# A change to a kernel

A Trainium2 kernel in Tile for eight cores. Each change is traced through the code before it is run; then its result is given, and at the end why.

## The inputs

From the reference program:

~~~python
kernel_name = 'mk_early_fusion_d1_tok_img1024_r4_a8685e'
~~~

The reference program's inputs, by name, type and shape, before any split over the cores:

~~~text
x: bfloat16 [8, 256, 64, 2]
txt: bfloat16 [8, 512, 256]
L0_tok_log_dt: bfloat16 [256]
L0_tok_inv_A_real: bfloat16 [256, 64]
L0_tok_A_imag: bfloat16 [256, 64]
L0_tok_B_ri: bfloat16 [256, 64, 2]
L0_attn_Wq: bfloat16 [256, 1024]
L0_attn_Wk: bfloat16 [256, 256]
L0_attn_Wv: bfloat16 [256, 256]
L0_attn_Wo: bfloat16 [1024, 256]
L0_ffn_Wr: bfloat16 [256, 8]
L0_ffn_br: bfloat16 [8]
L0_ffn_W1: bfloat16 [8, 256, 512]
L0_ffn_b1: bfloat16 [8, 512]
L0_ffn_W2: bfloat16 [8, 512, 256]
L0_ffn_b2: bfloat16 [8, 256]
~~~

## The kernel

This version passes the check below.

~~~python
import numpy as np
import concourse.bass as bass
import concourse.tile as tile
from concourse import mybir
F32 = mybir.dt.float32
F16 = mybir.dt.float16
BF16 = mybir.dt.bfloat16
ACT = mybir.ActivationFunctionType
ALU = mybir.AluOpType
GROUPS = [list(range(8))]
EPS = 1e-5
NTXT = 512
NTOK = 256
L = 768
def input_shard_spec():
    c = ("core_a", "core_b", "hbm")
    return {
        "x": (None, c, None, None),
        "txt": (c, None, None),
        "L0_tok_log_dt": (c,),
        "L0_tok_inv_A_real": (c, None),
        "L0_tok_A_imag": (c, None),
        "L0_tok_B_ri": (c, None, None),
    }
def rope_table():
    inv = 1.0 / 10000.0 ** (np.arange(0, 64, 2, dtype=np.float64) / 64)
    f = np.arange(L, dtype=np.float64)[None, :] * inv[:, None]
    cos, sin = np.cos(f), np.sin(f)
    c64 = np.concatenate([cos, cos], 0)
    s64 = np.concatenate([-sin, sin], 0)
    return np.stack([np.tile(c64, (2, 1)), np.tile(s64, (2, 1))], 1).astype(np.float16)
def kernel(tc, ins, outs):
    nc = tc.nc
    out = outs[0]
    PS = bass.MemoryType.PSUM
    pe, dve, act, pool = nc.tensor, nc.vector, nc.scalar, nc.gpsimd
    cs_d = nc.inline_tensor(rope_table(), name="rope_cs")
    idb_d = nc.inline_tensor(np.eye(128, dtype=np.float32), name="ident_f32")
    with (
        tc.tile_pool(name="w", bufs=1) as wp,
        tc.tile_pool(name="wk", bufs=2) as wk,
        tc.tile_pool(name="pp", bufs=1) as pp,
        tc.tile_pool(name="sh", bufs=1) as sh_pool,
        tc.tile_pool(name="ps_s", bufs=2, space=PS) as ps_s,
        tc.tile_pool(name="ps_o", bufs=2, space=PS) as ps_o,
        tc.tile_pool(name="ps_m", bufs=2, space=PS) as ps_m,
    ):
        txt_sb = wp.tile([128, 4, 256], BF16, name="txt_sb")
        nc.sync.dma_start(txt_sb[:], ins["txt"][0].rearrange("(t p) d -> p t d", p=128))
        idf = wp.tile([128, 128], F32, name="idf")
        nc.scalar.dma_start(idf[:], idb_d[:])
        wqk = wp.tile([128, 2, 1280], BF16, name="wqk")
        nc.sync.dma_start(wqk[:, :, 1024:1280], ins["L0_attn_Wk"][:, :].rearrange("(k p) n -> p k n", p=128))
        wq_src = ins["L0_attn_Wq"][:, :].rearrange("(k p) (a s g d) -> p k a s g d", p=128, a=2, s=2, g=4)
        wq_dst = wqk[:, :, 0:1024].rearrange("p k (a g s d) -> p k a g s d", a=2, g=4, s=2)
        for a in range(2):
            for s in range(2):
                for k in range(2):
                    nc.sync.dma_start(wq_dst[:, k, a, :, s, :], wq_src[:, k, a, s])
        a32 = wp.tile([32, 2, 64], BF16, name="a32")
        b32 = wp.tile([32, 64, 2], BF16, name="b32")
        ldt = wp.tile([32, 1], BF16, name="ldt")
        nc.scalar.dma_start(ldt[:], ins["L0_tok_log_dt"][:].unsqueeze(1))
        nc.scalar.dma_start(a32[:, 0, :], ins["L0_tok_inv_A_real"][:, :])
        nc.sync.dma_start(a32[:, 1, :], ins["L0_tok_A_imag"][:, :])
        nc.sync.dma_start(b32[:], ins["L0_tok_B_ri"][:, :, :])
        xs = wp.tile([128, 2, 64, 2], BF16, name="xs")
        nc.sync.dma_start(
            xs[:], ins["x"][:, :, :, :].rearrange("c h n r -> (c h) (n r)").rearrange("(t p) f -> p t f", p=128)
            .rearrange("p t (n r) -> p t n r", r=2)
        )
        cs = wp.tile([128, 2, L], F16, name="cs")
        nc.sync.dma_start(cs[:], cs_d[:, :, :])
        wv = wp.tile([128, 2, 256], BF16, name="wv")
        nc.sync.dma_start(wv[:], ins["L0_attn_Wv"][:, :].rearrange("(k p) n -> p k n", p=128))
        wo = wp.tile([128, 8, 256], BF16, name="wo")
        nc.sync.dma_start(wo[:], ins["L0_attn_Wo"][:, :].rearrange("(k p) n -> p k n", p=128))
        wr = wp.tile([128, 2, 8], BF16, name="wr")
        nc.sync.dma_start(wr[:], ins["L0_ffn_Wr"][:, :].rearrange("(k p) n -> p k n", p=128))
        br = wp.tile([128, 8], BF16, name="br")
        nc.sync.dma_start(br[:], ins["L0_ffn_br"][:].partition_broadcast(128))
        b1r = wp.tile([32, 128], BF16, name="b1r")
        nc.sync.dma_start(b1r[:], ins["L0_ffn_b1"][:, :].rearrange("e (f p) -> (e f) p", p=128))
        b2s = wp.tile([8, 256], BF16, name="b2s")
        nc.sync.dma_start(b2s[:], ins["L0_ffn_b2"][:, :])
        w1 = wp.tile([128, 8, 2, 512], BF16, name="w1")
        w2 = wp.tile([128, 8, 4, 256], BF16, name="w2")
        for e0 in (0, 4):
            nc.sync.dma_start(w1[:, e0:e0 + 4], ins["L0_ffn_W1"][e0:e0 + 4].rearrange("e (k p) n -> p e k n", p=128))
            nc.sync.dma_start(w2[:, e0:e0 + 4], ins["L0_ffn_W2"][e0:e0 + 4].rearrange("e (k p) n -> p e k n", p=128))
        idh = wp.tile([128, 128], F16, name="idh")
        dve.tensor_copy(idh[:], idf[:])
        idb = wp.tile([128, 128], BF16, name="idb")
        dve.tensor_copy(idb[:], idf[:])
        wsw = wp.tile([128, 2, 1280], BF16, name="wsw")
        for kt in range(2):
            src = wqk[:, kt, :].rearrange("p (h s d) -> p h s d", s=2, d=32)
            dst = wsw[:, kt, :].rearrange("p (h s d) -> p h s d", s=2, d=32)
            for s in range(2):
                dve.tensor_copy(dst[:, :, s, :], src[:, :, 1 - s, :])
        xnT = wp.tile([128, 2, L], F16, name="xnT")
        qT = wp.tile([128, 8, L], F16, name="qT")
        kT = wp.tile([128, 2, L], F16, name="kT")
        vt = wp.tile([128, 6, 4, 65], F16, name="vt")
        dve.memset(vt[:, :, :, 64:65], 1.0)
        xtok = wp.tile([128, 2, 256], F32, name="xtok")
        def resid(t):
            return xtok[:, t, :] if t < 2 else txt_sb[:, t - 2, :]
        def layer_norm(srcs, dst, tag):
            n = len(srcs)
            mv = wk.tile([128, n, 2], F32, name="mv" + tag, tag="mv" + tag)
            for i, s in enumerate(srcs):
                st = wk.tile([128, 6], F32, name="st" + tag, tag="st")
                dve.bn_stats(st[:], s)
                dve.bn_aggr(mv[:, i, :], st[:])
            r = wk.tile([128, n], F32, name="rs" + tag, tag="rs" + tag)
            ve = wk.tile([128, n], F32, name="ve" + tag, tag="ve" + tag)
            dve.tensor_scalar(ve[:], mv[:, :, 1], EPS, None, op0=ALU.add)
            act.activation(r[:], ve[:], ACT.Ln)
            act.activation(r[:], r[:], ACT.Exp, scale=-0.5)
            nb = wk.tile([128, n], F32, name="nb" + tag, tag="nb" + tag)
            dve.scalar_tensor_tensor(nb[:], mv[:, :, 0], -1.0, r[:], op0=ALU.mult, op1=ALU.mult)
            for i, s in enumerate(srcs):
                if i % 2 == 0:
                    act.activation(dst[:, i, :], s, ACT.Identity, scale=r[:, i:i + 1], bias=nb[:, i:i + 1])
                else:
                    dve.tensor_scalar(dst[:, i, :], s, r[:, i:i + 1], nb[:, i:i + 1], op0=ALU.mult, op1=ALU.add)
        def transpose_x(xn, n, dstT, c0):
            pt = ps_m.tile([128, 2, n, 128], F16, name="pt", tag="m")
            for i in range(n):
                for k in range(2):
                    pe.transpose(pt[:, k, i, :], xn[:, i, k * 128:(k + 1) * 128], idh[:])
            act.activation(dstT[:, 0, c0:c0 + 128 * n], pt[:, 0].rearrange("p a b -> p (a b)"), ACT.Copy)
            dve.tensor_copy(dstT[:, 1, c0:c0 + 128 * n], pt[:, 1].rearrange("p a b -> p (a b)"))
        def qk_cols(w, j):
            return lambda k: w[:, k, j * 128:(j + 1) * 128]
        def project(j, c0, n, dst, add_eng):
            ps = ps_s.tile([128, 2, 512], F32, name="ps_q", tag="s")
            for v, w in enumerate((wqk, wsw)):
                cols = qk_cols(w, j)
                for k in range(2):
                    pe.matmul(ps[:, v, 0:n], cols(k), xnT[:, k, c0:c0 + n], start=k == 0, stop=k == 1)
            t = wk.tile([128, 2, 512], F16, name="t_rope", tag="t_rope", bufs=3)
            dve.tensor_tensor(t[:, :, 0:n], ps[:, :, 0:n], cs[:, :, c0:c0 + n], op=ALU.mult)
            add_eng.tensor_tensor(dst, t[:, 0, 0:n], t[:, 1, 0:n], op=ALU.add)
        def project_v(t):
            ps = ps_m.tile([128, 256], F32, name="ps_v", tag="m")
            for k in range(2):
                pe.matmul(ps[:], xnT[:, k, t * 128:(t + 1) * 128], wv[:, k, :], start=k == 0, stop=k == 1)
            dve.tensor_copy(vt[:, t, :, 0:64], ps[:].rearrange("p (v d) -> p v d", v=4))
        def scores(j, kt, c0, n, p):
            ps = ps_s.tile([128, 2, 512], F32, name="ps_s", tag="s")
            kp = j // 4
            for s in range(2):
                pe.matmul(ps[:, s, 0:n], kT[64 * s:64 * s + 64, kp, kt * 128:(kt + 1) * 128],
                          qT[64 * s:64 * s + 64, j, c0:c0 + n], start=True, stop=True)
            act.activation(p[:, :, 0:n], ps[:, :, 0:n], ACT.Exp, scale=0.125)
        rinv = wp.tile([128, 6, 16], F32, name="rinv")
        on = wp.tile([128, 6, 16, 64], F16, name="on")
        def values(j, kts, ptiles, t0, nt):
            kp, g = divmod(j, 4)
            for s in range(2):
                head = 8 * kp + 4 * s + g
                po = ps_o.tile([128, 4, 65], F32, name="po", tag="o")
                for i, kt in enumerate(kts):
                    for q in range(nt):
                        pe.matmul(po[:, q, :], ptiles[kt][:, s, q * 128:(q + 1) * 128], vt[:, kt, 2 * kp + s, :],
                                  start=i == 0 and q == 0, stop=i == len(kts) - 1, skip_group_check=True)
                r = rinv[:, t0:t0 + nt, head]
                dve.reciprocal(r, po[:, 0:nt, 64])
                dve.tensor_tensor(on[:, t0:t0 + nt, head, :], po[:, 0:nt, 0:64],
                                  r.unsqueeze(2).to_broadcast([128, nt, 64]), op=ALU.mult)
        h2 = wp.tile([128, 6, 256], F32, name="h2")
        def out_proj(t):
            pt = ps_m.tile([128, 8, 128], F16, name="pt_o", tag="m")
            flat = on[:, t].rearrange("p h d -> p (h d)")
            for i in range(8):
                pe.transpose(pt[:, i, :], flat[:, i * 128:(i + 1) * 128], idh[:])
            oT = wk.tile([128, 8, 128], F16, name="oT", tag="oT")
            dve.tensor_copy(oT[:], pt[:])
            ph = ps_m.tile([128, 256], F32, name="ps_h", tag="m")
            for i in range(8):
                pe.matmul(ph[:], oT[:, i, :], wo[:, i, :], start=i == 0, stop=i == 7)
            dve.tensor_tensor(h2[:, t, :], ph[:], resid(t), op=ALU.add)
        xn_txt = wk.tile([128, 4, 256], F16, name="xn_txt", tag="xn")
        layer_norm([txt_sb[:, i, :] for i in range(4)], xn_txt, "a")
        transpose_x(xn_txt, 4, xnT, NTOK)
        project(8, NTOK, NTXT, kT[:, 0, NTOK:L], dve)
        project(0, NTOK, NTXT, qT[:, 0, NTOK:L], dve)
        pr = ps_o.tile([128, 5, 16], F32, name="pr", tag="o")
        for hh in range(2):
            idc = idb[0:32, hh * 16:hh * 16 + 16]
            o = slice(hh * 64, hh * 64 + 64)
            pe.matmul(pr[o, 0, :], ldt[:].to_broadcast([32, 64]), idc, start=True, stop=True)
            pe.matmul(pr[o, 1, :], a32[:, 0, :], idc, start=True, stop=True)
            pe.matmul(pr[o, 2, :], a32[:, 1, :], idc, start=True, stop=True)
            pe.matmul(pr[o, 3, :], b32[:, :, 0], idc, start=True, stop=True)
            pe.matmul(pr[o, 4, :], b32[:, :, 1], idc, start=True, stop=True)
        pc = ps_m.tile([128, 2, 2, 64], F32, name="pc", tag="m")
        idv = idb[:].rearrange("p (c h j) -> p c h j", c=4, h=2)
        for hh in range(2):
            for r in range(2):
                for t in range(2):
                    pe.matmul(pc[hh * 64:hh * 64 + 64, r, t, :], xs[:, t, :, r], idv[:, :, hh, :], start=True, stop=True)
        dea = wk.tile([128, 2, 16], F32, name="dea", bufs=1)
        act.activation(dea[:], pr[:, 0:2, :], ACT.Exp)
        z = wk.tile([128, 2, 16], F32, name="z", bufs=1)
        dve.scalar_tensor_tensor(z[:, 0, :], dea[:, 1, :], -0.5, dea[:, 0, :], op0=ALU.mult, op1=ALU.mult)
        dve.scalar_tensor_tensor(z[:, 1, :], pr[:, 2, :], 0.5, dea[:, 0, :], op0=ALU.mult, op1=ALU.mult)
        zz = wk.tile([128, 2, 16], F32, name="zz", bufs=1)
        dve.tensor_tensor(zz[:], z[:], z[:], op=ALU.mult)
        s2 = wk.tile([128, 4, 16], F32, name="s2", bufs=1)
        dve.tensor_tensor(s2[:, 0, :], zz[:, 0, :], zz[:, 1, :], op=ALU.add)
        dve.tensor_scalar(s2[:, 3, :], s2[:, 0, :], -1.0, 1.0, op0=ALU.mult, op1=ALU.add)
        dve.scalar_tensor_tensor(s2[:, 1, :], z[:, 0, :], -2.0, s2[:, 0, :], op0=ALU.mult, op1=ALU.add)
        dve.tensor_scalar(s2[:, 1, :], s2[:, 1, :], 1.0, None, op0=ALU.add)
        dve.reciprocal(s2[:, 2, :], s2[:, 1, :])
        W = sh_pool.tile([128, 2, 65, 16], F32, name="W", offset=0)
        dve.memset(W[:, 0, 0, :], 1.0)
        dve.memset(W[:, 1, 0, :], 0.0)
        dve.tensor_tensor(W[:, 0, 1, :], s2[:, 3, :], s2[:, 2, :], op=ALU.mult)
        dve.scalar_tensor_tensor(W[:, 1, 1, :], z[:, 1, :], 2.0, s2[:, 2, :], op0=ALU.mult, op1=ALU.mult)
        T = sh_pool.tile([128, 2, 32, 16], F32, name="cT", offset=12416)
        U = sh_pool.tile([128, 2, 32, 16], F32, name="cU", offset=16512)
        def cmul(dr, di, a, b, shape, tag):
            m = shape[2]
            ar = a.to_broadcast(shape)
            Tv, Uv = T[:, :, 0:m, :], U[:, :, 0:m, :]
            dve.tensor_tensor(Tv, ar, b[:, 0:1].to_broadcast(shape), op=ALU.mult)
            dve.tensor_tensor(Uv, ar, b[:, 1:2].to_broadcast(shape), op=ALU.mult)
            dve.tensor_tensor(dr, Tv[:, 0], Uv[:, 1], op=ALU.subtract)
            dve.tensor_tensor(di, Tv[:, 1], Uv[:, 0], op=ALU.add)
        m = 1
        while m < 64:
            cmul(W[:, 0, m + 1:2 * m + 1, :], W[:, 1, m + 1:2 * m + 1, :],
                 W[:, :, 1:m + 1, :], W[:, :, m:m + 1, :], [128, 2, m, 16], "w")
            m *= 2
        E = wk.tile([128, 2, 4, 16], F32, name="E", bufs=1)
        dve.tensor_copy(E[:, :, 0, :], W[:, :, 0, :])
        dve.tensor_copy(E[:, :, 1, :], W[:, :, 64, :])
        cmul(E[:, 0, 2:3, :], E[:, 1, 2:3, :], E[:, :, 1:2, :], E[:, :, 1:2, :], [128, 2, 1, 16], "e")
        cmul(E[:, 0, 3:4, :], E[:, 1, 3:4, :], E[:, :, 1:2, :], E[:, :, 2:3, :], [128, 2, 1, 16], "e")
        Bs = wk.tile([128, 2, 1, 16], F32, name="Bs", bufs=1)
        dve.tensor_copy(Bs[:, :, 0, :], pr[:, 3:5, :])
        BE = wk.tile([128, 2, 4, 16], F32, name="BE", bufs=1)
        cmul(BE[:, 0], BE[:, 1], E[:], Bs[:], [128, 2, 4, 16], "b")
        C = wk.tile([128, 2, 8, 16], F32, name="C", bufs=1)
        act.activation(C[:], pc[:].rearrange("p r t (c j) -> p r (t c) j", j=16), ACT.Copy)
        G16 = sh_pool.tile([128, 2, 16, 4, 8], F16, name="G16", offset=20608)
        W16 = sh_pool.tile([128, 2, 16, 64], F16, name="W16", offset=8320)
        for r in range(2):
            act.activation(W16[:, r].rearrange("p j a -> p a j"), W[:, r, 0:64, :], ACT.Copy)
        for b in range(4):
            sh = [128, 2, 8, 16]
            Tv, Uv = T[:, :, 0:8, :], U[:, :, 0:8, :]
            dve.tensor_tensor(Tv, C[:], BE[:, 0:1, b:b + 1, :].to_broadcast(sh), op=ALU.mult)
            dve.tensor_tensor(Uv, C[:], BE[:, 1:2, b:b + 1, :].to_broadcast(sh), op=ALU.mult)
            gr = G16[:, 0, :, b, :].rearrange("p j c -> p c j")
            gi = G16[:, 1, :, b, :].rearrange("p j c -> p c j")
            dve.tensor_tensor(gr, Tv[:, 0], Uv[:, 1], op=ALU.subtract)
            dve.scalar_tensor_tensor(gi, Tv[:, 1], -1.0, Uv[:, 0], op0=ALU.mult, op1=ALU.subtract)
        snd = wp.tile([128, 8, 2, 32], F32, name="snd")
        rcv = wp.tile([128, 8, 2, 32], F32, name="rcv")
        kps = [ps_o.tile([128, 16, 2, 8], F32, name="kps%d" % hh, tag="o") for hh in range(2)]
        for j in range(16):
            for bh in range(2):
                for r in range(2):
                    for hh in range(2):
                        h = slice(hh * 64, hh * 64 + 64)
                        rhs = G16[h, r, j].rearrange("p (k b) c -> p k b c", b=2)[:, :, bh, :]
                        pe.matmul(kps[hh][bh * 64:bh * 64 + 64, j], W16[h, r, j, :], rhs, start=r == 0, stop=r == 1)
        for hh in range(2):
            act.activation(snd[:, :, :, hh * 16:hh * 16 + 16].rearrange("p c k j -> p j k c"), kps[hh][:], ACT.Copy, scale=2.0)
        with tc.collective(replica_groups=GROUPS, shared_outs=[rcv[:]], sems=1) as cc:
            inc = cc.remote_dma_broadcast_einops(
                rcv[:].rearrange("p c k h -> p c (k h)"), snd[:].rearrange("p c k h -> p c (k h)"),
                remote_sem=cc.sems[0], rearrange="R P S F -> S P R F")
            cc.wait_inc(cc.sems[0], inc, acquire=[rcv[:]])
        NP1 = 4
        P = {}
        TXTK = [2, 3, 4, 5]
        def p_tile(j, kt):
            return pp.tile([128, 2, 512], BF16, name="p_%d_%d" % (j, kt), tag="p", bufs=21)
        def first_phase(j):
            if j:
                project(j, NTOK, NTXT, qT[:, j, NTOK:L], pool)
            for kt in TXTK:
                P[j, kt] = p_tile(j, kt)
                scores(j, kt, NTOK, NTXT, P[j, kt])
        for t in range(2, 6):
            project_v(t)
        for j in range(NP1):
            first_phase(j)
        project(9, NTOK, NTXT, kT[:, 1, NTOK:L], dve)
        pt = ps_o.tile([128, 2, 256], F32, name="pt_tok", tag="o")
        rcl = wp.tile([128, 2, 8, 32], F32, name="rcl")
        dve.tensor_copy(rcl[:].rearrange("p k c h -> p c k h"), rcv[:])
        for t in range(2):
            for k in range(2):
                pe.transpose(pt[:, t, k * 128:(k + 1) * 128],
                             rcl[:, k, 4 * t:4 * t + 4, :].rearrange("p c h -> p (c h)"), idf[:])
        dve.tensor_copy(xtok[:], pt[:])
        xn_tok = wk.tile([128, 2, 256], F16, name="xn_tok", tag="xn")
        layer_norm([xtok[:, i, :] for i in range(2)], xn_tok, "b")
        transpose_x(xn_tok, 2, xnT, 0)
        for kp in range(2):
            project(8 + kp, 0, NTOK, kT[:, kp, 0:NTOK], dve)
        for t in range(2):
            project_v(t)
        def finish_pair(j):
            for kt in (0, 1):
                P[j, kt] = p_tile(j, kt)
                scores(j, kt, NTOK, NTXT, P[j, kt])
            values(j, TXTK + [0, 1], {kt: P[j, kt] for kt in range(6)}, 2, 4)
        for j in range(8):
            if j >= NP1:
                first_phase(j)
            else:
                pass
            finish_pair(j)
            project(j, 0, NTOK, qT[:, j, 0:NTOK], pool)
        def image_pair(j):
            pts = {}
            for kt in range(0, 6, 2):
                p = pp.tile([128, 2, 2, 256], BF16, name="pb", tag="p", bufs=21)
                ps = ps_s.tile([128, 2, 2, 256], F32, name="ps_b", tag="s")
                kp = j // 4
                for i in range(2):
                    for s in range(2):
                        pe.matmul(ps[:, s, i, :], kT[64 * s:64 * s + 64, kp, (kt + i) * 128:(kt + i + 1) * 128],
                                  qT[64 * s:64 * s + 64, j, 0:256], start=True, stop=True)
                act.activation(p[:], ps[:], ACT.Exp, scale=0.125)
                pts[kt] = p[:, :, 0, :]
                pts[kt + 1] = p[:, :, 1, :]
            values(j, list(range(6)), pts, 0, 2)
        pb1 = ps_m.tile([128, 32], F32, name="pb1", tag="m")
        pe.matmul(pb1[:], b1r[:], idb[0:32, 0:32], start=True, stop=True)
        b1T = wp.tile([128, 8, 4], F32, name="b1T")
        dve.tensor_copy(b1T[:].rearrange("p e f -> p (e f)"), pb1[:])
        x2T = wp.tile([128, 2, L], F16, name="x2T")
        gate = wp.tile([128, 6, 8], F32, name="gate")
        acc = h2
        def router(t0, nt):
            xn = wk.tile([128, 4, 256], F16, name="xn2", tag="xn2")
            layer_norm([h2[:, t0 + i, :] for i in range(nt)], xn, "c%d" % nt)
            transpose_x(xn, nt, x2T, t0 * 128)
            pl = ps_m.tile([128, 4, 8], F32, name="pl", tag="m")
            lg = wk.tile([128, 4, 8], F32, name="lg", tag="lg")
            m8 = wk.tile([128, 4, 8], F32, name="m8", tag="m8")
            for i in range(nt):
                for k in range(2):
                    pe.matmul(pl[:, i, :], x2T[:, k, (t0 + i) * 128:(t0 + i + 1) * 128], wr[:, k, :], start=k == 0, stop=k == 1)
            dve.tensor_tensor(lg[:, 0:nt], pl[:, 0:nt], br[:].unsqueeze(1).to_broadcast([128, nt, 8]), op=ALU.add)
            for i in range(nt):
                dve.max(m8[:, i, :], lg[:, i, :])
            sh = [128, nt, 8]
            keep = wk.tile([128, 4, 8], F32, name="keep", tag="keep")
            ex = wk.tile([128, 4, 8], F32, name="ex", tag="ex")
            dve.tensor_tensor(keep[:, 0:nt], lg[:, 0:nt], m8[:, 0:nt, 1:2].to_broadcast(sh), op=ALU.is_ge)
            dve.tensor_tensor(ex[:, 0:nt], lg[:, 0:nt], m8[:, 0:nt, 0:1].to_broadcast(sh), op=ALU.subtract)
            act.activation(ex[:, 0:nt], ex[:, 0:nt], ACT.Exp)
            dve.tensor_tensor(ex[:, 0:nt], ex[:, 0:nt], keep[:, 0:nt], op=ALU.mult)
            sm = wk.tile([128, 4], F32, name="sm", tag="sm")
            dve.reduce_sum(sm[:, 0:nt], ex[:, 0:nt], axis=mybir.AxisListType.X)
            dve.reciprocal(sm[:, 0:nt], sm[:, 0:nt])
            dve.tensor_tensor(gate[:, t0:t0 + nt, :], ex[:, 0:nt], sm[:, 0:nt].unsqueeze(2).to_broadcast(sh), op=ALU.mult)
            g16 = wk.tile([128, 4, 8], F16, name="g16", tag="g16")
            dve.tensor_copy(g16[:, 0:nt], gate[:, t0:t0 + nt, :])
            pg = ps_m.tile([8, 4, 128], F16, name="pg", tag="m")
            for i in range(nt):
                pe.transpose(pg[:, i, :], g16[:, i, :], idh[:])
            gT = wk.tile([8, 4, 128], F16, name="gT", tag="gT")
            dve.tensor_copy(gT[:, 0:nt], pg[:, 0:nt])
            for i in range(0, nt, 2):
                pa = ps_m.tile([128, 2, 256], F32, name="pa", tag="m")
                for q in range(2):
                    pe.matmul(pa[:, q, :], gT[:, i + q, :], b2s[:], start=True, stop=True)
                dve.tensor_tensor(acc[:, t0 + i:t0 + i + 2, :], pa[:], h2[:, t0 + i:t0 + i + 2, :], op=ALU.add)
        res = wp.tile([128, 6, 256], BF16, name="res")
        def experts(t0, nt):
            n = nt * 128
            for e in range(8):
                hT = wk.tile([128, 4, 512], F16, name="hT", tag="hT", bufs=2)
                for f in range(4):
                    ph = ps_m.tile([128, 512], F32, name="ph", tag="m")
                    for k in range(2):
                        pe.matmul(ph[:, 0:n], w1[:, e, k, f * 128:(f + 1) * 128], x2T[:, k, t0 * 128:t0 * 128 + n], start=k == 0, stop=k == 1)
                    dve.tensor_scalar(hT[:, f, 0:n], ph[:, 0:n], b1T[:, e, f:f + 1], 0.0, op0=ALU.add, op1=ALU.max)
                for i in range(0, nt, 2):
                    py = ps_o.tile([128, 2, 256], F32, name="py", tag="o")
                    for q in range(2):
                        for f in range(4):
                            pe.matmul(py[:, q, :], hT[:, f, (i + q) * 128:(i + q + 1) * 128], w2[:, e, f, :], start=f == 0, stop=f == 3)
                    for q in range(2):
                        t = t0 + i + q
                        dst = acc[:, t, :] if e < 7 else res[:, t, :]
                        dve.scalar_tensor_tensor(dst, py[:, q, :], gate[:, t, e:e + 1], acc[:, t, :], op0=ALU.mult, op1=ALU.add)
        land = [sh_pool.tile([128, 8, 512], BF16, name="land%d" % i, offset=8192 * i) for i in range(3)]
        def send(i):
            src = res[:, 2 * i:2 * i + 2, :].rearrange("p t d -> p (t d)")
            with tc.collective(replica_groups=GROUPS, shared_outs=[land[i][:]], sems=1) as cc:
                inc = cc.remote_dma_broadcast_einops(land[i][:], src, remote_sem=cc.sems[0], repeat="R p f -> S p R f")
                cc.wait_inc(cc.sems[0], inc, acquire=[land[i][:]])
            for q in range(2):
                t = 2 * i + q
                nc.sync.dma_start(out[:, t * 128:(t + 1) * 128, :].rearrange("c p d -> p c d"),
                                  land[i][:, :, q * 256:(q + 1) * 256])
        for t in range(2, 6):
            out_proj(t)
        router(2, 4)
        for j in range(8):
            image_pair(j)
        experts(2, 4)
        send(1)
        send(2)
        for t in range(2):
            out_proj(t)
        router(0, 2)
        experts(0, 2)
        send(0)
~~~

## The check

Each version is built for the chip and then run in the instruction-level simulator with its race detector on. The run must end, and the outputs must be finite and agree with the reference within bounds. A version can fail by a data race, a semaphore race, a deadlock, NaN or inf, wrong values, a read of memory that it has not written, or a refusal by the build. The simulator fills memory that was never written with NaN and refuses most reads of bytes that still belong to an earlier tile. Tile gives a tile its slot at its first write; tiles of one tag take their slots in the order in which the code first writes them, while other ready work may be reordered; a deadlock over slots is found when the kernel is built.

## Change 1, to the kernel above

~~~diff
--- before.py
+++ after.py
@@ -45,6 +45,7 @@
         tc.tile_pool(name="ps_o", bufs=2, space=PS) as ps_o,
         tc.tile_pool(name="ps_m", bufs=2, space=PS) as ps_m,
     ):
+        act.preload_act_table_set("natural_log_exp_and_others")
         txt_sb = wp.tile([128, 4, 256], BF16, name="txt_sb")
         nc.sync.dma_start(txt_sb[:], ins["txt"][0].rearrange("(t p) d -> p t d", p=128))
         idf = wp.tile([128, 128], F32, name="idf")
@@ -53,51 +54,48 @@
         nc.sync.dma_start(wqk[:, :, 1024:1280], ins["L0_attn_Wk"][:, :].rearrange("(k p) n -> p k n", p=128))
         wq_src = ins["L0_attn_Wq"][:, :].rearrange("(k p) (a s g d) -> p k a s g d", p=128, a=2, s=2, g=4)
         wq_dst = wqk[:, :, 0:1024].rearrange("p k (a g s d) -> p k a g s d", a=2, g=4, s=2)
-        for a in range(2):
+        def load_wq(a):
             for s in range(2):
                 for k in range(2):
                     nc.sync.dma_start(wq_dst[:, k, a, :, s, :], wq_src[:, k, a, s])
+        load_wq(0)
         a32 = wp.tile([32, 2, 64], BF16, name="a32")
         b32 = wp.tile([32, 64, 2], BF16, name="b32")
         ldt = wp.tile([32, 1], BF16, name="ldt")
         nc.scalar.dma_start(ldt[:], ins["L0_tok_log_dt"][:].unsqueeze(1))
         nc.scalar.dma_start(a32[:, 0, :], ins["L0_tok_inv_A_real"][:, :])
         nc.sync.dma_start(a32[:, 1, :], ins["L0_tok_A_imag"][:, :])
+        cs = wp.tile([128, 2, L], F16, name="cs")
+        nc.sync.dma_start(cs[:], cs_d[:, :, :])
         nc.sync.dma_start(b32[:], ins["L0_tok_B_ri"][:, :, :])
         xs = wp.tile([128, 2, 64, 2], BF16, name="xs")
         nc.sync.dma_start(
             xs[:], ins["x"][:, :, :, :].rearrange("c h n r -> (c h) (n r)").rearrange("(t p) f -> p t f", p=128)
             .rearrange("p t (n r) -> p t n r", r=2)
         )
-        cs = wp.tile([128, 2, L], F16, name="cs")
-        nc.sync.dma_start(cs[:], cs_d[:, :, :])
         wv = wp.tile([128, 2, 256], BF16, name="wv")
         nc.sync.dma_start(wv[:], ins["L0_attn_Wv"][:, :].rearrange("(k p) n -> p k n", p=128))
+        load_wq(1)
         wo = wp.tile([128, 8, 256], BF16, name="wo")
-        nc.sync.dma_start(wo[:], ins["L0_attn_Wo"][:, :].rearrange("(k p) n -> p k n", p=128))
         wr = wp.tile([128, 2, 8], BF16, name="wr")
-        nc.sync.dma_start(wr[:], ins["L0_ffn_Wr"][:, :].rearrange("(k p) n -> p k n", p=128))
         br = wp.tile([128, 8], BF16, name="br")
-        nc.sync.dma_start(br[:], ins["L0_ffn_br"][:].partition_broadcast(128))
         b1r = wp.tile([32, 128], BF16, name="b1r")
-        nc.sync.dma_start(b1r[:], ins["L0_ffn_b1"][:, :].rearrange("e (f p) -> (e f) p", p=128))
         b2s = wp.tile([8, 256], BF16, name="b2s")
-        nc.sync.dma_start(b2s[:], ins["L0_ffn_b2"][:, :])
         w1 = wp.tile([128, 8, 2, 512], BF16, name="w1")
         w2 = wp.tile([128, 8, 4, 256], BF16, name="w2")
-        for e0 in (0, 4):
-            nc.sync.dma_start(w1[:, e0:e0 + 4], ins["L0_ffn_W1"][e0:e0 + 4].rearrange("e (k p) n -> p e k n", p=128))
-            nc.sync.dma_start(w2[:, e0:e0 + 4], ins["L0_ffn_W2"][e0:e0 + 4].rearrange("e (k p) n -> p e k n", p=128))
+        def late_loads():
+            nc.sync.dma_start(wo[:], ins["L0_attn_Wo"][:, :].rearrange("(k p) n -> p k n", p=128))
+            nc.sync.dma_start(wr[:], ins["L0_ffn_Wr"][:, :].rearrange("(k p) n -> p k n", p=128))
+            nc.sync.dma_start(br[:], ins["L0_ffn_br"][:].partition_broadcast(128))
+            nc.sync.dma_start(b1r[:], ins["L0_ffn_b1"][:, :].rearrange("e (f p) -> (e f) p", p=128))
+            nc.sync.dma_start(b2s[:], ins["L0_ffn_b2"][:, :])
+        def load_experts(e, n):
+            nc.sync.dma_start(w1[:, e:e + n], ins["L0_ffn_W1"][e:e + n].rearrange("e (k p) n -> p e k n", p=128))
+            nc.sync.dma_start(w2[:, e:e + n], ins["L0_ffn_W2"][e:e + n].rearrange("e (k p) n -> p e k n", p=128))
         idh = wp.tile([128, 128], F16, name="idh")
         dve.tensor_copy(idh[:], idf[:])
         idb = wp.tile([128, 128], BF16, name="idb")
         dve.tensor_copy(idb[:], idf[:])
-        wsw = wp.tile([128, 2, 1280], BF16, name="wsw")
-        for kt in range(2):
-            src = wqk[:, kt, :].rearrange("p (h s d) -> p h s d", s=2, d=32)
-            dst = wsw[:, kt, :].rearrange("p (h s d) -> p h s d", s=2, d=32)
-            for s in range(2):
-                dve.tensor_copy(dst[:, :, s, :], src[:, :, 1 - s, :])
         xnT = wp.tile([128, 2, L], F16, name="xnT")
         qT = wp.tile([128, 8, L], F16, name="qT")
         kT = wp.tile([128, 2, L], F16, name="kT")
@@ -132,44 +130,59 @@
                     pe.transpose(pt[:, k, i, :], xn[:, i, k * 128:(k + 1) * 128], idh[:])
             act.activation(dstT[:, 0, c0:c0 + 128 * n], pt[:, 0].rearrange("p a b -> p (a b)"), ACT.Copy)
             dve.tensor_copy(dstT[:, 1, c0:c0 + 128 * n], pt[:, 1].rearrange("p a b -> p (a b)"))
-        def qk_cols(w, j):
-            return lambda k: w[:, k, j * 128:(j + 1) * 128]
-        def project(j, c0, n, dst, add_eng):
-            ps = ps_s.tile([128, 2, 512], F32, name="ps_q", tag="s")
-            for v, w in enumerate((wqk, wsw)):
-                cols = qk_cols(w, j)
+        def project(cols, dst, add_eng):
+            n = cols[0][2]
+            m = len(cols)
+            ps = ps_m.tile([128, m, n], F32, name="ps_q", tag="m")
+            for i, (j, c0, _) in enumerate(cols):
                 for k in range(2):
-                    pe.matmul(ps[:, v, 0:n], cols(k), xnT[:, k, c0:c0 + n], start=k == 0, stop=k == 1)
-            t = wk.tile([128, 2, 512], F16, name="t_rope", tag="t_rope", bufs=3)
-            dve.tensor_tensor(t[:, :, 0:n], ps[:, :, 0:n], cs[:, :, c0:c0 + n], op=ALU.mult)
-            add_eng.tensor_tensor(dst, t[:, 0, 0:n], t[:, 1, 0:n], op=ALU.add)
+                    pe.matmul(ps[:, i, :], wqk[:, k, j * 128:(j + 1) * 128], xnT[:, k, c0:c0 + n],
+                              start=k == 0, stop=k == 1)
+            c0 = cols[0][1]
+            q16 = wk.tile([128, m, n], F16, name="q16", tag="q16", bufs=3)
+            act.activation(q16[:], ps[:], ACT.Copy)
+            qs = wk.tile([128, m, n], F16, name="qs", tag="qs", bufs=3)
+            for o in range(4):
+                last = nc.sync.dma_start(qs[32 * o:32 * o + 32], q16[32 * (o ^ 1):32 * (o ^ 1) + 32])
+            sh = [128, m, n]
+            t = wk.tile([128, m, n], F16, name="t_rope", tag="t_rope", bufs=2)
+            dve.tensor_tensor(t[:], q16[:], cs[:, 0:1, c0:c0 + n].to_broadcast(sh), op=ALU.mult)
+            u = wk.tile([128, m, n], F16, name="u_rope", tag="u_rope", bufs=2)
+            dve.tensor_tensor(u[:], qs[:], cs[:, 1:2, c0:c0 + n].to_broadcast(sh), op=ALU.mult)
+            add_eng.tensor_tensor(dst, t[:], u[:], op=ALU.add)
+            return last
         def project_v(t):
             ps = ps_m.tile([128, 256], F32, name="ps_v", tag="m")
             for k in range(2):
                 pe.matmul(ps[:], xnT[:, k, t * 128:(t + 1) * 128], wv[:, k, :], start=k == 0, stop=k == 1)
             dve.tensor_copy(vt[:, t, :, 0:64], ps[:].rearrange("p (v d) -> p v d", v=4))
-        def scores(j, kt, c0, n, p):
-            ps = ps_s.tile([128, 2, 512], F32, name="ps_s", tag="s")
+        def scores(j, kt, c0):
+            p = pp.tile([128, 2, 2, 256], BF16, name="p", tag="p", bufs=22)
+            ps = ps_s.tile([128, 2, 2, 256], F32, name="ps_s", tag="s")
             kp = j // 4
-            for s in range(2):
-                pe.matmul(ps[:, s, 0:n], kT[64 * s:64 * s + 64, kp, kt * 128:(kt + 1) * 128],
-                          qT[64 * s:64 * s + 64, j, c0:c0 + n], start=True, stop=True)
-            act.activation(p[:, :, 0:n], ps[:, :, 0:n], ACT.Exp, scale=0.125)
+            for i in range(2):
+                for s in range(2):
+                    pe.matmul(ps[:, s, i, :], kT[64 * s:64 * s + 64, kp, (kt + i) * 128:(kt + i + 1) * 128],
+                              qT[64 * s:64 * s + 64, j, c0:c0 + 256], start=True, stop=True)
+            act.activation(p[:], ps[:], ACT.Exp, scale=0.125)
+            return p
         rinv = wp.tile([128, 6, 16], F32, name="rinv")
         on = wp.tile([128, 6, 16, 64], F16, name="on")
-        def values(j, kts, ptiles, t0, nt):
+        def values(j, pt, t0):
             kp, g = divmod(j, 4)
-            for s in range(2):
-                head = 8 * kp + 4 * s + g
-                po = ps_o.tile([128, 4, 65], F32, name="po", tag="o")
-                for i, kt in enumerate(kts):
-                    for q in range(nt):
-                        pe.matmul(po[:, q, :], ptiles[kt][:, s, q * 128:(q + 1) * 128], vt[:, kt, 2 * kp + s, :],
-                                  start=i == 0 and q == 0, stop=i == len(kts) - 1, skip_group_check=True)
-                r = rinv[:, t0:t0 + nt, head]
-                dve.reciprocal(r, po[:, 0:nt, 64])
-                dve.tensor_tensor(on[:, t0:t0 + nt, head, :], po[:, 0:nt, 0:64],
-                                  r.unsqueeze(2).to_broadcast([128, nt, 64]), op=ALU.mult)
+            po = ps_o.tile([128, 2, 2, 65], F32, name="po", tag="o")
+            first = True
+            for i, kt in enumerate((2, 4, 0)):
+                for d in range(2):
+                    for s in range(2):
+                        for q in range(2):
+                            pe.matmul(po[:, s, q, :], pt[kt][:, s, d, q * 128:(q + 1) * 128], vt[:, kt + d, 2 * kp + s, :],
+                                      start=first, stop=i == 2 and d == 1, skip_group_check=True)
+                            first = False
+            hv = rinv[:, t0:t0 + 2, 8 * kp:8 * kp + 8].rearrange("p t (s g) -> p s t g", g=4)[:, :, :, g]
+            dve.reciprocal(hv, po[:, :, :, 64])
+            ov = on[:, t0:t0 + 2, 8 * kp:8 * kp + 8, :].rearrange("p t (s g) d -> p s t g d", g=4)[:, :, :, g, :]
+            dve.tensor_tensor(ov, po[:, :, :, 0:64], hv.unsqueeze(3).to_broadcast([128, 2, 2, 64]), op=ALU.mult)
         h2 = wp.tile([128, 6, 256], F32, name="h2")
         def out_proj(t):
             pt = ps_m.tile([128, 8, 128], F16, name="pt_o", tag="m")
@@ -185,8 +198,12 @@
         xn_txt = wk.tile([128, 4, 256], F16, name="xn_txt", tag="xn")
         layer_norm([txt_sb[:, i, :] for i in range(4)], xn_txt, "a")
         transpose_x(xn_txt, 4, xnT, NTOK)
-        project(8, NTOK, NTXT, kT[:, 0, NTOK:L], dve)
-        project(0, NTOK, NTXT, qT[:, 0, NTOK:L], dve)
+        def project_k_txt(kp, eng):
+            project([(8 + kp, NTOK, NTXT)], kT[:, kp:kp + 1, NTOK:L], eng)
+        def project_q(j, c0, eng):
+            return project([(j, c0, 256), (j + 1, c0, 256)], qT[:, j:j + 2, c0:c0 + 256], eng)
+        project_k_txt(0, dve)
+        project_q(0, 256, dve)
         pr = ps_o.tile([128, 5, 16], F32, name="pr", tag="o")
         for hh in range(2):
             idc = idb[0:32, hh * 16:hh * 16 + 16]
@@ -276,67 +293,11 @@
                 rcv[:].rearrange("p c k h -> p c (k h)"), snd[:].rearrange("p c k h -> p c (k h)"),
                 remote_sem=cc.sems[0], rearrange="R P S F -> S P R F")
             cc.wait_inc(cc.sems[0], inc, acquire=[rcv[:]])
-        NP1 = 4
-        P = {}
-        TXTK = [2, 3, 4, 5]
-        def p_tile(j, kt):
-            return pp.tile([128, 2, 512], BF16, name="p_%d_%d" % (j, kt), tag="p", bufs=21)
-        def first_phase(j):
-            if j:
-                project(j, NTOK, NTXT, qT[:, j, NTOK:L], pool)
-            for kt in TXTK:
-                P[j, kt] = p_tile(j, kt)
-                scores(j, kt, NTOK, NTXT, P[j, kt])
-        for t in range(2, 6):
-            project_v(t)
-        for j in range(NP1):
-            first_phase(j)
-        project(9, NTOK, NTXT, kT[:, 1, NTOK:L], dve)
-        pt = ps_o.tile([128, 2, 256], F32, name="pt_tok", tag="o")
-        rcl = wp.tile([128, 2, 8, 32], F32, name="rcl")
-        dve.tensor_copy(rcl[:].rearrange("p k c h -> p c k h"), rcv[:])
-        for t in range(2):
-            for k in range(2):
-                pe.transpose(pt[:, t, k * 128:(k + 1) * 128],
-                             rcl[:, k, 4 * t:4 * t + 4, :].rearrange("p c h -> p (c h)"), idf[:])
-        dve.tensor_copy(xtok[:], pt[:])
-        xn_tok = wk.tile([128, 2, 256], F16, name="xn_tok", tag="xn")
-        layer_norm([xtok[:, i, :] for i in range(2)], xn_tok, "b")
-        transpose_x(xn_tok, 2, xnT, 0)
-        for kp in range(2):
-            project(8 + kp, 0, NTOK, kT[:, kp, 0:NTOK], dve)
-        for t in range(2):
-            project_v(t)
-        def finish_pair(j):
-            for kt in (0, 1):
-                P[j, kt] = p_tile(j, kt)
-                scores(j, kt, NTOK, NTXT, P[j, kt])
-            values(j, TXTK + [0, 1], {kt: P[j, kt] for kt in range(6)}, 2, 4)
-        for j in range(8):
-            if j >= NP1:
-                first_phase(j)
-            else:
-                pass
-            finish_pair(j)
-            project(j, 0, NTOK, qT[:, j, 0:NTOK], pool)
-        def image_pair(j):
-            pts = {}
-            for kt in range(0, 6, 2):
-                p = pp.tile([128, 2, 2, 256], BF16, name="pb", tag="p", bufs=21)
-                ps = ps_s.tile([128, 2, 2, 256], F32, name="ps_b", tag="s")
-                kp = j // 4
-                for i in range(2):
-                    for s in range(2):
-                        pe.matmul(ps[:, s, i, :], kT[64 * s:64 * s + 64, kp, (kt + i) * 128:(kt + i + 1) * 128],
-                                  qT[64 * s:64 * s + 64, j, 0:256], start=True, stop=True)
-                act.activation(p[:], ps[:], ACT.Exp, scale=0.125)
-                pts[kt] = p[:, :, 0, :]
-                pts[kt + 1] = p[:, :, 1, :]
-            values(j, list(range(6)), pts, 0, 2)
-        pb1 = ps_m.tile([128, 32], F32, name="pb1", tag="m")
-        pe.matmul(pb1[:], b1r[:], idb[0:32, 0:32], start=True, stop=True)
         b1T = wp.tile([128, 8, 4], F32, name="b1T")
-        dve.tensor_copy(b1T[:].rearrange("p e f -> p (e f)"), pb1[:])
+        def ffn_setup():
+            pb1 = ps_m.tile([128, 32], F32, name="pb1", tag="m")
+            pe.matmul(pb1[:], b1r[:], idb[0:32, 0:32], start=True, stop=True)
+            dve.tensor_copy(b1T[:].rearrange("p e f -> p (e f)"), pb1[:])
         x2T = wp.tile([128, 2, L], F16, name="x2T")
         gate = wp.tile([128, 6, 8], F32, name="gate")
         acc = h2
@@ -377,24 +338,40 @@
                     pe.matmul(pa[:, q, :], gT[:, i + q, :], b2s[:], start=True, stop=True)
                 dve.tensor_tensor(acc[:, t0 + i:t0 + i + 2, :], pa[:], h2[:, t0 + i:t0 + i + 2, :], op=ALU.add)
         res = wp.tile([128, 6, 256], BF16, name="res")
-        def experts(t0, nt):
-            n = nt * 128
-            for e in range(8):
-                hT = wk.tile([128, 4, 512], F16, name="hT", tag="hT", bufs=2)
+        def expert_in(e, t0, hT, engs):
+            for f2 in range(0, 4, 2):
+                ph = ps_m.tile([128, 2, 256], F32, name="ph", tag="m")
+                for f in range(2):
+                    for k in range(2):
+                        pe.matmul(ph[:, f, :], w1[:, e, k, (f2 + f) * 128:(f2 + f + 1) * 128],
+                                  x2T[:, k, t0 * 128:t0 * 128 + 256], start=k == 0, stop=k == 1)
+                for f in range(2):
+                    b = b1T[:, e, f2 + f:f2 + f + 1]
+                    if engs[f2 + f] is act:
+                        act.activation(hT[:, f2 + f, :], ph[:, f, :], ACT.Relu, bias=b)
+                    else:
+                        dve.tensor_scalar(hT[:, f2 + f, :], ph[:, f, :], b, 0.0, op0=ALU.add, op1=ALU.max)
+        def expert_out(e, t0, hT):
+            py = ps_m.tile([128, 2, 256], F32, name="py", tag="m")
+            for q in range(2):
                 for f in range(4):
-                    ph = ps_m.tile([128, 512], F32, name="ph", tag="m")
-                    for k in range(2):
-                        pe.matmul(ph[:, 0:n], w1[:, e, k, f * 128:(f + 1) * 128], x2T[:, k, t0 * 128:t0 * 128 + n], start=k == 0, stop=k == 1)
-                    dve.tensor_scalar(hT[:, f, 0:n], ph[:, 0:n], b1T[:, e, f:f + 1], 0.0, op0=ALU.add, op1=ALU.max)
-                for i in range(0, nt, 2):
-                    py = ps_o.tile([128, 2, 256], F32, name="py", tag="o")
-                    for q in range(2):
-                        for f in range(4):
-                            pe.matmul(py[:, q, :], hT[:, f, (i + q) * 128:(i + q + 1) * 128], w2[:, e, f, :], start=f == 0, stop=f == 3)
-                    for q in range(2):
-                        t = t0 + i + q
-                        dst = acc[:, t, :] if e < 7 else res[:, t, :]
-                        dve.scalar_tensor_tensor(dst, py[:, q, :], gate[:, t, e:e + 1], acc[:, t, :], op0=ALU.mult, op1=ALU.add)
+                    pe.matmul(py[:, q, :], hT[:, f, q * 128:(q + 1) * 128], w2[:, e, f, :], start=f == 0, stop=f == 3)
+            for q in range(2):
+                t = t0 + q
+                dst = acc[:, t, :] if e < 7 else res[:, t, :]
+                dve.scalar_tensor_tensor(dst, py[:, q, :], gate[:, t, e:e + 1], acc[:, t, :], op0=ALU.mult, op1=ALU.add)
+        def ffn_steps(t0, engs):
+            steps = [lambda: out_proj(t0), lambda: out_proj(t0 + 1), lambda: router(t0, 2)]
+            tiles = {}
+            def step(e):
+                if e < 8:
+                    tiles[e] = wk.tile([128, 4, 256], BF16, name="hT", tag="hT", bufs=3)
+                    expert_in(e, t0, tiles[e], engs)
+                if e:
+                    expert_out(e - 1, t0, tiles[e - 1])
+            steps += [lambda e=e: step(e) for e in range(9)]
+            steps.append(lambda: send(t0 // 2))
+            return steps
         land = [sh_pool.tile([128, 8, 512], BF16, name="land%d" % i, offset=8192 * i) for i in range(3)]
         def send(i):
             src = res[:, 2 * i:2 * i + 2, :].rearrange("p t d -> p (t d)")
@@ -405,16 +382,70 @@
                 t = 2 * i + q
                 nc.sync.dma_start(out[:, t * 128:(t + 1) * 128, :].rearrange("c p d -> p c d"),
                                   land[i][:, :, q * 256:(q + 1) * 256])
-        for t in range(2, 6):
-            out_proj(t)
-        router(2, 4)
-        for j in range(8):
-            image_pair(j)
-        experts(2, 4)
-        send(1)
-        send(2)
-        for t in range(2):
-            out_proj(t)
-        router(0, 2)
-        experts(0, 2)
-        send(0)
+        def weave(units, steps):
+            done = 0
+            for i, u in enumerate(units):
+                u()
+                want = len(steps) * (i + 1) // len(units)
+                while done < want:
+                    steps[done]()
+                    done += 1
+        def image_tokens():
+            pt = ps_m.tile([128, 2, 256], F32, name="pt_tok", tag="m")
+            rcl = wp.tile([128, 2, 8, 32], F32, name="rcl")
+            dve.tensor_copy(rcl[:].rearrange("p k c h -> p c k h"), rcv[:])
+            for t in range(2):
+                for k in range(2):
+                    pe.transpose(pt[:, t, k * 128:(k + 1) * 128],
+                                 rcl[:, k, 4 * t:4 * t + 4, :].rearrange("p c h -> p (c h)"), idf[:])
+            dve.tensor_copy(xtok[:], pt[:])
+            xn_tok = wk.tile([128, 2, 256], F16, name="xn_tok", tag="xn")
+            layer_norm([xtok[:, i, :] for i in range(2)], xn_tok, "b")
+            transpose_x(xn_tok, 2, xnT, 0)
+            project([(8, 0, 256), (9, 0, 256)], kT[:, 0:2, 0:256], dve)
+            for t in range(2):
+                project_v(t)
+        def block(t0, steps, steps2=None):
+            c0 = t0 * 128
+            P = {}
+            def unit(j, kt):
+                P[j, kt] = scores(j, kt, c0)
+            def value(j):
+                values(j, {kt: P[j, kt] for kt in (0, 2, 4)}, t0)
+            if steps2 is None:
+                units = []
+                for j in range(8):
+                    for kt in (2, 4, 0):
+                        def u(j=j, kt=kt):
+                            unit(j, kt)
+                            if kt == 2 and j:
+                                value(j - 1)
+                        units.append(u)
+                weave(units, steps)
+            else:
+                weave([lambda j=j, kt=kt: unit(j, kt) for j in range(8) for kt in (2, 4)], steps)
+                def u2(j):
+                    unit(j, 0)
+                    if j:
+                        value(j - 1)
+                weave([lambda j=j: u2(j) for j in range(8)], steps2)
+            value(7)
+        first = [lambda: project_q(2, 256, dve), lambda: project_k_txt(1, dve), lambda: project_q(4, 256, dve)]
+        def q6():
+            sp = project_q(6, 256, dve)
+            with tc.issue_after(sp.ins):
+                late_loads()
+                for e in range(0, 8, 2):
+                    load_experts(e, 2)
+        first.append(q6)
+        first += [lambda t=t: project_v(t) for t in range(2, 6)]
+        first.append(image_tokens)
+        second = [lambda j=j: project_q(j, 512, pool) for j in range(0, 8, 2)]
+        block(2, first, second)
+        weave_b = ffn_steps(2, [act, dve, dve, dve])
+        weave_b[3:3] = [lambda j=j: project_q(j, 0, pool) for j in range(0, 8, 2)]
+        ffn_setup()
+        block(4, weave_b)
+        block(0, ffn_steps(4, [act, dve, dve, dve]))
+        for f in ffn_steps(0, [act, dve, act, dve]):
+            f()
~~~

### Trace

1. Hunks in order.
 - (a) `act.preload_act_table_set(...)` opens the kernel on ScalarE.
 - (b) Loads are reordered: `load_wq(0)`, `cs` earlier, `load_wq(1)` after `wv`. `late_loads` and `load_experts` become functions. `wsw` is removed.
 - (c) `project` takes a column list. It uses one ps_m bank of tag "m", plus q16 and qs (bufs 3) and t_rope and u_rope (bufs 2). Partition halves are swapped by four DMAs.
 - (d) `scores` handles two key tiles by 256 queries, with p bufs=22. `values` keeps both `s` in one `po` of tag "o".
 - (e) The old phases are removed and `ffn_setup` becomes a function.
 - (f) Experts run 256 tokens at a time: hT BF16 bufs 3, ph and py in "m", Relu partly on ScalarE.
 - (g) `weave`, `block`, `image_tokens` and `issue_after` set the new order.

2. Table preload and ScalarE functions. The functions used are Ln, Exp, Identity, Copy and Relu. The Trainium skill on ScalarE says a set with both exp and ln exists under this name, and that relu, copy and identity are filler in every set. It also says a missing function gives garbage silently, but that the back end places a load before each activation that needs one. No function falls outside.

3. Rope by swap. The old `wsw` put source half `1 - s` of each 64-wide head at half s. The output partition block o therefore held the raw block o^1. Now `qs[32 * o:32 * o + 32]` is copied from `q16[32 * (o ^ 1):...]`: o=0 takes 32..63, o=1 takes 0..31, o=2 takes 96..127, o=3 takes 64..95. All 128 partitions of qs are written before `u` reads them. `cs[:, 1]` holds -sin then sin for each 64 rows, as before. Shapes: m=1, n=512 gives `kT[:, kp:kp + 1, 256:768]`; m=2, n=256 gives `qT[:, j:j + 2, c0:c0 + 256]`. The pair shares c0, so `cols[0][1]` serves both. The mathematics is the same, with one extra F16 rounding.

4. PSUM in `project`. Size is 512 fp32, one bank. Column group i=0 starts and stops before i=1 starts. The second start clears bits over the bank, but the PSUM page says it clears bits and not data, and group 0 needs no further addition. The values survive.

5. `scores` banks. `ps[:, s, i, :]` strides s by 512 fp32, so s=0 writes the first bank and s=1 the second. The row tiles at 0 and 64 therefore never share a bank. Two slots of two banks make 4; "o" adds 2 and "m" adds 2: eight banks exactly.

6. `values`. `po` is 2·2·65 = 260 fp32 (1040 bytes). Does one `start` suffice for four regions? Only the very first matmul (kt=2, d=0, s=0, q=0) clears the bank; s=0,q=1 and both s=1 regions find clear bits and overwrite on disjoint columns, then the remaining five key tiles add. This is the idiom of the PSUM page. Operand `pt[kt][:, s, d, q*128:...]` matches the Exp layout (s, i, query), and `vt[:, kt + d, 2 * kp + s, :]` matches key tile kt+d. `hv` is (p, s, t) with head 8kp+4s+g and `po[:, :, :, 64]` is (p, s, q). `ov` is (p, s, t, 64). Shapes agree.

7. First weave, 9 steps over 16 units, `want = 9*(i+1)//16`. Before it, `project_k_txt(0)` and `project_q(0, 256)` supply j=0,1. At i=1 q2/3 is issued, at i=3 K of kp=1, at i=5 q4/5, at i=7 q6/7. Then V for 2..5 come at i=8, 10, 12, 14, and image_tokens at i=15. Unit i=4 needs j=2: done. Unit i=8 needs j=4 and kp=1: done. Unit i=12 needs j=6: done. All reads follow their writes.

8. Second weave of block(2). `unit(0, 0)` reads `kT[:, 0, 0:256]`, written in image_tokens. `value(0)` at j=1 reads vt 0..5, all written (and the ones column by the memset). Steps at i=1, 3, 5, 7 write qT at 512:768. Block(4) has 24 units and 17 steps, the four c0=0 projections among them, so block(0) finds qT 0:256 ready.

9. Slots of "p". Is 22 enough? After the first weave 16 tiles live; u2(0) makes 17, u2(1) makes 18, then `value(0)` releases three. Each later trip adds one and releases three. In blocks 4 and 0 about four live. No value needs a tile that comes after a blocked one.

10. Slots of "m" and "o". pc is read into C with no later "m" tile required for that. `pt_tok` waits on rcv, whose send depends on kps and not on a later "m" tile. In router pt, pl, pg, pa come one after another. In experts ph tiles are consumed into hT, and py(e-1) needs only hT(e-1); three hT slots cover two live ones. pr releases after Bs, before the second kps; po follows kps. No cycle appears.

11. Late loads. Are wo, wr, br, b1r, b2s, w1, w2 traced before a reader? They are issued at i=7 of block(2); `ffn_setup` and `out_proj(2)` come after block(2). Experts 0..7 are covered by e=0,2,4,6. The NoSync edge to `sp.ins` sits on the same SP engine, and sp depends on no late load.

12. FFN order. `out_proj(2)` and `(3)` read `on[:, 2:4]`, complete after `value(7)` of block(2). Tiles 4, 5 are read in block(0), tiles 0, 1 at the end. Expert step 8 runs only `expert_out(7)`, which writes res, then send. Lambdas bind e and j by default values; `tiles` is per call.

13. ScalarE and VectorE read different halves of one `ph` bank. Could they collide? The skill says even read against read collides. Tile serialises same-bank pairs of two engines within a tensor, and ph is one tensor, so this is ordered.

14. Sends. land1 overlaps W16, cT and the last 128 bytes of W. A peer's send(1) follows its receipt of this core's snd, itself computed from those tiles. shared_outs also goes through the collective's handshake. Order remains 1, 2, 0 on every core.

15. Space per partition: p +2048, wsw −5120, rope 6144 to 10240, hT 8192 to 6144: these four sum to −1024. GPSIMD additions touch only SBUF.

16. Weighing. No step left a fault. Precision changes are F16 q before rotation and BF16 hT, against BF16 weights already. The riskiest new access is the qs swap by DMA, closed by the four copies covering all partitions and by Tile's dependencies. The unseen builder calls `preload_act_table_set` and `.ins` leave slight doubt. The forecast is a pass.

Verdict before the run: it passes the check (chance of passing: 85 in 100).

### Result

The version passed the check.

## Why change 1 passed

A near version read memory that it had not written, or went out of bounds:

~~~text
concourse.bass_interp.WorkerFailure: Worker process crashed during simulation: 1 (exit code 1), 2 (exit code 1), 3 (exit code 1), 4 (exit code 1), 5 (exit code 1), 6 (exit code 1), 7 (exit code 1), 8 (exit code 1)
Worker 1 raised RuntimeError: Attempt to read data for sbuf tensor qT_155 (id: 25) accessed memory that's uninitialized
(The other workers' errors are in this exception's `raised`, and on stderr.)
~~~

From that version to this one:

~~~diff
--- before.py
+++ after.py
@@ -432,5 +432,4 @@
             value(7)
         first = [lambda: project_q(2, 256, dve), lambda: project_k_txt(1, dve), lambda: project_q(4, 256, dve)]
-        first += [lambda t=t: project_v(t) for t in range(2, 6)]
         def q6():
             sp = project_q(6, 256, dve)
@@ -439,5 +438,7 @@
                 for e in range(0, 8, 2):
                     load_experts(e, 2)
-        first += [q6, image_tokens]
+        first.append(q6)
+        first += [lambda t=t: project_v(t) for t in range(2, 6)]
+        first.append(image_tokens)
         second = [lambda j=j: project_q(j, 512, pool) for j in range(0, 8, 2)]
         block(2, first, second)
~~~

The place most easily broken is the order in which `weave` issues the writers of `qT`. Nothing ties `unit(j, kt)` to the projection it needs except the position of that projection in `first`. The rule comes from the code: `u()` runs before the steps allowed by `want = len(steps) * (i + 1) // len(units)`, and Tile can only order a read after a write that was traced earlier.

There are 16 units and 9 steps in both versions. Here `first.append(q6)` precedes the four `project_v` steps, so `q6` is the fourth step and runs after unit i=7, where 9·8//16 = 4. Pair j=6 is first read by unit i=12, so its `qT` columns 256:512 are written in time.

In the near version the `project_v` line stood ahead of `first += [q6, image_tokens]`. That made `q6` the eighth step. `want` reaches 8 only at i=14, since 9·14//16 = 7 and 9·15//16 = 8. Units i=12 and 13 (j=6) and i=14 (j=7, kt=2) therefore read `qT` before its write. The message names `qT_155` as uninitialized; it does not print the pair, so j=6 at i=12 is the likely first read.

The moved V steps lose nothing, because `value(0)` comes only in the second weave.

The trace in hindsight. The forecast was right. Step 7 decided it: it placed q6/7 at i=7, before unit i=12, with V at i=8, 10, 12, 14 and image tokens at i=15, and the recount agrees. Step 16 named the qs swap as riskiest, whereas the near run points to the order that step 7 had already closed. The pass settles, for the check, the doubt in step 16 about `preload_act_table_set` and `.ins`. The handshake behind `shared_outs` in step 14 rests on lines that are not printed; its other reason, the receipt of snd, stands on the printed code. Behaviour on a chip was not run.

To carry over. Where producers are woven between consumers by a count such as `want`, compute for each producer the unit after which it runs and compare that with the first unit that reads its output, whenever the list order or the counts change.
